# A change to a kernel

A Trainium2 kernel in Tile for eight cores. Each change is traced through the code before it is run; then its result is given, and at the end why.

## The inputs

From the reference program:

~~~python
kernel_name = 'mk_xattn_ffn_d1_seqx_r4_750c02'
~~~

The reference program's inputs, by name, type and shape, before any split over the cores:

~~~text
x: bfloat16 [16, 128, 512]
ctx_2048: bfloat16 [16, 128, 512]
L0_xattn_w_in: bfloat16 [384, 128]
L0_xattn_b_in: bfloat16 [384]
L0_xattn_w_out: bfloat16 [128, 128]
L0_xattn_b_out: bfloat16 [128]
L0_xattn_w_ct: bfloat16 [128, 128]
L0_xattn_b_ct: bfloat16 [128]
L0_ffn_Wr: bfloat16 [16, 512]
L0_ffn_bias: bfloat16 [16]
L0_ffn_Wg: bfloat16 [16, 512, 256]
L0_ffn_Wu: bfloat16 [16, 512, 256]
L0_ffn_Wd: bfloat16 [16, 256, 512]
L0_ffn_sWg: bfloat16 [512, 256]
L0_ffn_sWu: bfloat16 [512, 256]
L0_ffn_sWd: bfloat16 [256, 512]
~~~

## The kernel

This version passes the check below.

~~~python
from contextlib import ExitStack
import numpy as np
import ml_dtypes
import concourse.bass as bass
from concourse import mybir
import concourse.replica_groups as rg
BF = mybir.dt.bfloat16
F32 = mybir.dt.float32
FP16 = mybir.dt.float16
U32 = mybir.dt.uint32
I32 = mybir.dt.int32
AF = mybir.ActivationFunctionType
ALU = mybir.AluOpType
AX = mybir.AxisListType
ET = mybir.EngineType
SH = ("core_a", "core_b", "hbm")
NE = 16
CAP = 56
XW = 256 + CAP
HEADS = ((0, 0), (0, 1), (1, 0), (1, 1), (0, 2), (0, 3), (1, 2), (1, 3))
def input_shard_spec():
    return {"x": (SH, None, None), "ctx_2048": (SH, None, None)}
def _consts():
    c = np.zeros((128, 416), np.float32)
    c[:, 0:128] = np.eye(128)
    p = np.arange(128) % 64
    k = np.arange(64)
    c[:, 128:192] = k[None, :] >= p[:, None]
    c[:, 192:256] = k[None, :] <= p[:, None]
    c[:, 256:272] = np.arange(16)[None, :]
    c[:, 272:400] = np.triu(np.ones((128, 128)), 1)
    for n, (_, i) in enumerate(HEADS):
        c[32 * i:32 * i + 32, 400 + n] = 1
    return c.astype(ml_dtypes.bfloat16)
def _band():
    p, k = np.arange(128)[:, None], np.arange(256)[None, :]
    m = (k >= p) & (k <= p + 128)
    m = np.stack([m & (k >= 64), m, m & (k < 192)], axis=1)
    return np.where(m, 0.0, -1e30).astype(ml_dtypes.bfloat16)
def kernel(tc, ins, outs):
    nc = tc.nc
    out = outs[0]
    x_d, ctx_d = ins["x"], ins["ctx_2048"]
    PS = bass.MemoryType.PSUM
    with (
        tc.tile_pool(name="sb", bufs=1) as sb,
        tc.tile_pool(name="wk", bufs=2) as wk,
        tc.tile_pool(name="ps", bufs=1, space=PS) as ps,
        ExitStack() as stack,
    ):
        pool_a = tc.tile_pool(name="pa", bufs=1, space=PS)
        pa = pool_a.__enter__()
        def big():
            return pa.tile([128, 2, 512], F32, name="big", tag="big", bufs=2)
        def one_bank():
            return PB[0].tile([128, 512], F32, name="ob", tag="ob", bufs=4)
        def acc():
            return ps.tile([128, 2, 512], F32, name="acc", tag="acc", bufs=1)
        def gen(shape=(128, 512), dt=F32):
            return ps.tile(list(shape), dt, name="gen", tag="gen", bufs=2)
        x = [sb.tile([128, 512], BF, name=f"x{b}") for b in range(2)]
        wqp = sb.tile([128, 2, 2, 128], BF, name="wqp")
        rows = sb.tile([1, 384], BF, name="rows")
        w_in = ins["L0_xattn_w_in"]
        with tc.manual_schedule(engines={ET.SP, ET.Activation, ET.DVE}):
            nc.sync.dma_start(out=x[0][:], in_=x_d[0])
            nc.scalar.dma_start(out=rows[:], in_=ins["L0_xattn_b_in"].rearrange("(o n) -> o n", o=1))
            nc.vector.memset(wqp[:], 0.0)
            for i in range(4):
                (nc.scalar if i % 2 else nc.sync).dma_start(out=wqp[32 * i:32 * i + 16], in_=w_in[0:256, :].rearrange("(j a i d) e -> i d j a e", j=2, a=2, i=4)[i])
            nc.scalar.preload_act_table_set("exp_and_others")
        cst = sb.tile([128, 416], BF, name="cst")
        cd = nc.inline_tensor(_consts(), name="cst_blob")
        nc.sync.dma_start(out=cst[:], in_=cd[:, :])
        win = sb.tile([128, 128], BF, name="win")
        nc.sync.dma_start(out=win[:], in_=w_in[256:384, :])
        nc.sync.dma_start(out=x[1][:], in_=x_d[1])
        rbo, rbc, rfb = (sb.tile([1, l], BF, name=n) for n, l in (("rbo", 128), ("rbc", 128), ("rfb", 16)))
        for t, n in ((rbo, "L0_xattn_b_out"), (rbc, "L0_xattn_b_ct"), (rfb, "L0_ffn_bias")):
            nc.sync.dma_start(out=t[:], in_=ins[n].rearrange("(o n) -> o n", o=1))
        wout = sb.tile([128, 128], BF, name="wout")
        nc.sync.dma_start(out=wout[:], in_=ins["L0_xattn_w_out"][:, :])
        wct = sb.tile([128, 128], BF, name="wct")
        nc.sync.dma_start(out=wct[:], in_=ins["L0_xattn_w_ct"][:, :])
        wr = sb.tile([16, 512], BF, name="wr")
        nc.sync.dma_start(out=wr[:], in_=ins["L0_ffn_Wr"][:, :])
        iota = sb.tile([128, 256], FP16, name="iota")
        nc.sync.dma_start(out=iota[:], in_=nc.inline_tensor(np.tile(np.arange(256, dtype=np.float16), (128, 1)), name="iota_blob")[:, :])
        ctx = sb.tile([128, 2, 512], BF, name="ctx")
        nc.sync.dma_start(out=ctx[:], in_=ctx_d.rearrange("b e t -> e b t"))
        wg = [sb.tile([128, 4, 256], BF, name=f"wg{s}") for s in range(NE + 1)]
        wu = [sb.tile([128, 4, 256], BF, name=f"wu{s}") for s in range(NE + 1)]
        wd = [sb.tile([128, 2, 512], BF, name=f"wd{s}") for s in range(NE + 1)]
        for s in range(NE + 1):
            g_d = ins["L0_ffn_sWg"][:, :] if s == 0 else ins["L0_ffn_Wg"][s - 1]
            u_d = ins["L0_ffn_sWu"][:, :] if s == 0 else ins["L0_ffn_Wu"][s - 1]
            d_d = ins["L0_ffn_sWd"][:, :] if s == 0 else ins["L0_ffn_Wd"][s - 1]
            nc.sync.dma_start(out=wg[s][:], in_=g_d.rearrange("(c p) i -> p c i", p=128))
            nc.sync.dma_start(out=wu[s][:], in_=u_d.rearrange("(c p) i -> p c i", p=128))
            nc.sync.dma_start(out=wd[s][:], in_=d_d.rearrange("(c p) h -> p c h", p=128))
        ident = cst[:, 0:128]
        tri = cst[:, 128:256].rearrange("p (a c) -> p a c", a=2)
        iota16 = cst[:, 256:272]
        pre_m = cst[:, 272:400]
        hmask = cst[:, 400:408]
        hot = sb.tile([128, 128], BF, name="hot")
        nc.vector.memset(hot[:], 0.0)
        ones = sb.tile([128, 512], BF, name="ones")
        nc.vector.memset(ones[:], 1.0)
        nhalf = sb.tile([128, 1], F32, name="nhalf")
        nc.vector.memset(nhalf[:], -0.5)
        rpad = sb.tile([1, 8, 32], BF, name="rpad")
        nc.vector.memset(rpad[:], 0.0)
        one = ones[0:1, 0:1]
        xp = [sb.tile([128, 640], BF, name=f"xn{b}") for b in range(2)]
        xn = [t[:, 64:576] for t in xp]
        qqt = [[sb.tile([128, 1280], BF, name=f"qq{b}{k}", tag=f"qq{b}{k}") for k in range(4)] for b in range(2)]
        qq = [[t[:].rearrange("p (h c) -> p h c", h=2) for t in r] for r in qqt]
        vt = [sb.tile([128, 8, 4, 34], BF, name=f"v{b}") for b in range(2)]
        wop = sb.tile([128, 4, 2, 16], BF, name="wop")
        bvp = sb.tile([1, 128], BF, name="bvp")
        for b in range(2):
            for o in (0, 576):
                nc.gpsimd.memset(xp[b][:, o:o + 64], 0.0)
        def prep_qq(b):
            for k in range(4):
                for o in (0, 576):
                    nc.gpsimd.memset(qq[b][k][:, :, o:o + 64], 0.0)
        def prep_vt(b):
            nc.gpsimd.memset(vt[b][:], 0.0)
            for a in range(2):
                nc.gpsimd.memset(vt[b][64 * a:64 * a + 64, :, :, 17 * a + 16:17 * a + 17], 1.0)
        wM = [sb.tile([128, 4, 128], BF, name=f"wM{p}") for p in range(2)]
        bqz = sb.tile([128, 8], BF, name="bqz")
        wv = sb.tile([128, 128], BF, name="wv")
        woT = sb.tile([128, 128], BF, name="woT")
        cols = sb.tile([128, 8], F32, name="cols")
        colc = sb.tile([128, 2], F32, name="colc")
        bvb = sb.tile([128, 1], BF, name="bvb")
        colo = sb.tile([128, 1], F32, name="colo")
        wrT = sb.tile([128, 4, 16], BF, name="wrT")
        x1 = [sb.tile([128, 512], F32, name=f"x1{b}") for b in range(2)]
        xn2 = [sb.tile([128, 512], BF, name=f"xn2{b}") for b in range(2)]
        xT = [sb.tile([128, 4, 128], BF, name=f"xT{b}") for b in range(2)]
        Mh = [sb.tile([128, 16], BF, name=f"Mh{b}") for b in range(2)]
        Gh = [sb.tile([128, 16], BF, name=f"Gh{b}") for b in range(2)]
        Ak = [sb.tile([128, 256], BF, name=f"Ak{b}") for b in range(2)]
        Ss = [sb.tile([128, 256], BF, name=f"Ss{b}") for b in range(2)]
        dg = [sb.tile([128, 2, 128], BF, name=f"dg{b}") for b in range(2)]
        SwT = [sb.tile([128, 2, 128], BF, name=f"SwT{b}") for b in range(2)]
        orow = [sb.tile([1, 2, 16], I32, name=f"orow{b}") for b in range(2)]
        fl = sb.tile([1, 2, 18], F32, name="fl")
        recs = sb.tile([128, 2, 2, 2, 8, 1], F32, name="recs")
        bad = sb.tile([1, 1], I32, name="bad")
        res = [sb.tile([128, 512], BF, name=f"res{b}") for b in range(2)]
        every = sb.tile([128, 8, 2, 512], BF, name="every")
        wt = acc()
        OV, FO, PB = {}, {}, []
        def warm(n):
            for _ in range(n):
                nc.tensor.matmul(wt[:, 0], lhsT=hot[:], rhs=ones[:], start=True, stop=True)
        def heat(b):
            nc.tensor.matmul(OV[b][:, 0, 272:512], lhsT=hot[:], rhs=ones[:, 0:240], start=False, stop=False, skip_group_check=True)
        pb = {}
        def prep_m():
            for p in range(2):
                mp = pb["m", p] = big()
                for z in range(2):
                    i = 2 * p + z
                    r = slice(32 * i, 32 * i + 16)
                    for a in range(2):
                        nc.tensor.matmul(mp[:, z, a * 128:a * 128 + 128], lhsT=wqp[r, 0, a, :], rhs=wqp[r, 1, a, :], start=True, stop=True, tile_position=(32 * i, 0))
        def prep_mc(p):
            dst = wM[p][:].rearrange("p (a z) e -> p z a e", a=2)
            src = pb["m", p][:, :, 0:256].rearrange("p z (a e) -> p z a e", a=2)
            nc.scalar.copy(dst, src) if p else nc.vector.tensor_copy(dst, src)
        def prep_c(k):
            if k == 0:
                pb[0] = gen((128, 128), BF)
                nc.tensor.transpose(pb[0][:], wop[:].rearrange("o i a d -> o (i a d)"), ident)
            elif k == 1:
                nc.scalar.copy(woT[:], pb[0][:])
            elif k == 2:
                cp = pb[1] = gen((128, 2))
                nc.tensor.matmul(cp[:, 0:1], lhsT=bvp[:], rhs=one, start=True, stop=True)
                nc.tensor.matmul(cp[:, 1:2], lhsT=rbc[:], rhs=one, start=True, stop=True)
            elif k == 3:
                nc.scalar.copy(bvb[:], pb[1][:, 0:1])
                nc.scalar.copy(colc[:], pb[1][:])
            elif k == 4:
                cp2 = pb[2] = gen((128, 1))
                nc.tensor.matmul(cp2[:], lhsT=woT[:], rhs=bvb[:], start=True, stop=False)
                nc.tensor.matmul(cp2[:], lhsT=rbo[:], rhs=one, start=False, stop=True)
            elif k == 5:
                nc.scalar.copy(colo[:], pb[2][:])
            elif k == 6:
                tpr = pb[3] = gen((128, 4, 16), BF)
                for c in range(4):
                    nc.tensor.transpose(tpr[:, c], wr[:, c * 128:(c + 1) * 128], ident[0:16, 0:16])
            else:
                nc.scalar.copy(wrT[:], pb[3][:])
        def ln_stats(src):
            st = wk.tile([128, 6], F32, name="st", tag="st")
            nc.vector.bn_stats(st[:], src)
            return st
        def ln_rs(st):
            mv = wk.tile([128, 2], F32, name="mv", tag="mv")
            nc.vector.bn_aggr(mv[:], st[:])
            ve = wk.tile([128, 1], F32, name="ve", tag="ve")
            nc.vector.tensor_scalar(ve[:], mv[:, 1:2], 1e-5, None, op0=ALU.add)
            rs = wk.tile([128, 1], F32, name="rs", tag="rs")
            nc.gpsimd.tensor_tensor(rs[:], ve[:], nhalf[:], op=ALU.pow)
            return mv, rs
        def ln_apply(src, dst, mr):
            nc.vector.tensor_scalar(dst, src, mr[0][:, 0:1], mr[1][:], op0=ALU.subtract, op1=ALU.mult)
        def qq_mm(b, n, p_=None):
            p_ = gen()[:] if p_ is None else p_
            nc.tensor.matmul(p_, lhsT=wM[n // 4][:, n % 4], rhs=xn[b], start=True, stop=True)
            return p_
        def qq_cp(b, n, p_, eng):
            dst, bias = qq[b][n // 2][:, n % 2, 64:576], cols[:, n:n + 1]
            if eng == "A":
                nc.scalar.activation(dst, p_, AF.Identity, bias=bias)
            else:
                nc.vector.tensor_scalar(dst, p_, bias, None, op0=ALU.add)
        def v_mm(b, g):
            pv = gen()
            if g == 0:
                for j in range(4):
                    nc.tensor.matmul(pv[:, j * 128:j * 128 + 128], lhsT=xp[b][:, 64 + j * 128:192 + j * 128], rhs=wv[:], start=True, stop=True)
            else:
                for j in range(5):
                    c0, c1 = (64 if j == 0 else 0), (64 if j == 4 else 128)
                    nc.tensor.matmul(pv[:, j * 128 - 64 + c0:j * 128 - 64 + c1], lhsT=xp[b][:, j * 128:128 + j * 128], rhs=wv[:, c0:c1], start=True, stop=True)
            return pv
        def v_cp(b, g, pv):
            pvv = pv[:].rearrange("p (j a h d) -> p j a h d", j=4, a=2, h=4)
            for a in range(2):
                k = a if g == 0 else 1 - a
                (nc.scalar.copy if a and b == 0 else nc.vector.tensor_copy)(vt[b][64 * a:64 * a + 64, k::2, :, 17 * a:17 * a + 16], pvv[64 * a:64 * a + 64, :, k])
        es, scs = {}, {}
        def S(u):
            b, p, j = u // 8, (u // 4) % 2, u % 4
            sc = scs[u] = big()
            for l in range(2):
                kb = 2 * j + l
                for a in range(2):
                    nc.tensor.matmul(
                        sc[64 * a:64 * a + 64, l, 0:384],
                        lhsT=xp[b][:, 64 + kb * 64:128 + kb * 64],
                        rhs=qq[b][2 * p + a][:, :, kb * 64:kb * 64 + 192],
                        start=True, stop=True, tile_position=(0, 64 * a))
        def X(u):
            e = es[u] = wk.tile([128, 4, 192], BF, name="e", tag="e", bufs=4)
            nc.scalar.activation(e[:].rearrange("p (z l) c -> p z (l c)", z=2), scs[u][:, :, 0:384], AF.Exp, scale=0.25)
        def mask(u):
            ev = es[u][:].rearrange("p l (s c) -> p l s c", s=3)[:, :, 0::2, :]
            (nc.gpsimd if u % 2 and u > 4 else nc.vector).tensor_tensor(ev, ev, tri.unsqueeze(1).to_broadcast([128, 4, 2, 64]), op=ALU.mult)
        def AV(u):
            b, p, j = u // 8, (u // 4) % 2, u % 4
            if u % 8 == 0:
                OV[b] = acc()
            ov = OV[b][:, :, 0:272].rearrange("p i (j z c) -> p i j z c", j=4, z=2)
            first = j == 0
            half, full = ((0, j - 1, 0, 64, 64), (1, j + 1, 128, 0, 64)), ((0, j, 64, 0, 128), (1, j, 0, 0, 128))
            for cs in ((full, half) if j == 0 else (half, full)):
                for z in range(2):
                    for l, q, c0, m0, m in cs:
                        if not 0 <= q < 4:
                            continue
                        nc.tensor.matmul(
                            ov[m0:m0 + m, p, q, z, :],
                            lhsT=es[u][:, 2 * l + z, c0:c0 + m],
                            rhs=vt[b][:, 2 * j + l, 2 * p + z, :],
                            start=first, stop=False,
                            tile_position=(0, m0), skip_group_check=True)
                        first = False
        def tail(b):
            t = {}
            for g in range(2):
                t["on", g] = wk.tile([128, 2, 2, 4, 16], BF, name=f"on{g}", tag=f"on{g}")
            t["st"] = wk.tile([128, 2, 6], F32, name="st2", tag="st2")
            def norm(g):
                ov = OV[b][:, :, 0:272].rearrange("p i (g c) -> p i g c", c=17)[:, :, 8 * g:8 * g + 8, :]
                rec = recs[:, b, g]
                nc.vector.reciprocal(rec, ov[:, :, :, 16:17])
                for k in range(2):
                    nc.vector.tensor_tensor(t["on", g][:, k], ov[:, :, 4 * k:4 * k + 4, 0:16], rec[:, :, 4 * k:4 * k + 4].to_broadcast([128, 2, 4, 16]), op=ALU.mult)
            def trans_mm(h0, h1):
                tp = gen((128, 512), BF)
                for k in range(2 * h0, 2 * h1):
                    nc.tensor.transpose(tp[:, k * 128:(k + 1) * 128], t["on", k // 2][:, k % 2].rearrange("p i g d -> p (i g d)"), ident)
                t["tp", h0] = tp
            def trans_cp(h0, h1, eng="A"):
                c = slice(256 * h0, 256 * h1)
                t["oT", h0] = wk.tile([128, 512], BF, name="oT", tag="oT")
                (nc.scalar.copy if eng == "A" else nc.vector.tensor_copy)(t["oT", h0][:, c], t["tp", h0][:, c])
            def wo_mm(h0, h1):
                c = slice(256 * h0, 256 * h1)
                t["po", h0] = gen()
                nc.tensor.matmul(t["po", h0][:, c], lhsT=woT[:], rhs=t["oT", h0][:, c], start=True, stop=True)
            def wo_cp(h0, h1):
                c = slice(256 * h0, 256 * h1)
                t["y", h0] = wk.tile([128, 512], BF, name="y", tag="y")
                nc.scalar.activation(t["y", h0][:, c], t["po", h0][:, c], AF.Relu, bias=colo[:])
                nc.vector.tensor_tensor(t["y", h0][:, c], t["y", h0][:, c], ctx[:, b, c], op=ALU.mult)
            def wc_mm(h0, h1):
                c = slice(256 * h0, 256 * h1)
                t["pc", h0] = gen()
                nc.tensor.matmul(t["pc", h0][:, c], lhsT=wct[:], rhs=t["y", h0][:, c], start=True, stop=True)
            def wc_cp(h0, h1):
                c = slice(256 * h0, 256 * h1)
                nc.vector.scalar_tensor_tensor(x1[b][:, c], t["pc", h0][:, c], colc[:, 1:2], x[b][:, c], op0=ALU.add, op1=ALU.add)
                for g in range(h0, h1):
                    nc.vector.bn_stats(t["st"][:, g], x1[b][:, 256 * g:256 * g + 256])
            def ln2a():
                t["mr"] = ln_rs(t["st"])
            def ln2b():
                for g in range(2):
                    ln_apply(x1[b][:, g * 256:g * 256 + 256], xn2[b][:, g * 256:g * 256 + 256], t["mr"])
            def xt_mm():
                tp = t["xt"] = gen((128, 4, 128), BF)
                for c in range(4):
                    nc.tensor.transpose(tp[:, c], xn2[b][:, c * 128:(c + 1) * 128], ident)
            def xt_cp():
                nc.vector.tensor_copy(xT[b][:], t["xt"][:])
            def lg_mm():
                pl = t["pl"] = gen((128, 16))
                for c in range(4):
                    nc.tensor.matmul(pl[:], lhsT=xT[b][:, c], rhs=wrT[:, c], start=(c == 0), stop=False)
                nc.tensor.matmul(pl[:], lhsT=ones[0:1, 0:128], rhs=rfb[:], start=False, stop=True)
            def route():
                lg = wk.tile([128, 16], F32, name="lg", tag="lg")
                m8 = wk.tile([128, 8], F32, name="m8", tag="m8")
                nm = wk.tile([128, 1], F32, name="nm", tag="nm")
                ix = wk.tile([128, 8], U32, name="ix", tag="ix")
                ixf = t["ixf"] = wk.tile([128, 2], F32, name="ixf", tag="ixf")
                oh = wk.tile([128, 16], BF, name="oh", tag="oh")
                gt = wk.tile([128, 16], BF, name="gt", tag="gt")
                ex = wk.tile([128, 16], F32, name="ex", tag="ex")
                z = t["z"] = wk.tile([128, 1], F32, name="z", tag="z")
                e2 = t["e2"] = wk.tile([128, 1], F32, name="e2", tag="e2")
                def r3():
                    nc.vector.tensor_scalar(nm[:], m8[:, 0:1], -1.0, None, op0=ALU.mult)
                    nc.scalar.activation(ex[:], lg[:], AF.Exp, bias=nm[:], accum_out=z[:])
                    nc.scalar.activation(e2[:], m8[:, 1:2], AF.Exp, bias=nm[:])
                return [
                    lambda: nc.vector.tensor_copy(lg[:], t["pl"][:]),
                    lambda: nc.vector.max(m8[:], lg[:]),
                    lambda: nc.vector.max_index(ix[:], m8[:], lg[:]),
                    lambda: nc.vector.tensor_copy(ixf[:], ix[:, 0:2]),
                    r3,
                    lambda: nc.vector.tensor_scalar(gt[:], iota16, ixf[:, 0:1], None, op0=ALU.is_gt),
                    lambda: nc.vector.tensor_scalar(oh[:], iota16, ixf[:, 0:1], None, op0=ALU.is_equal),
                    lambda: nc.vector.scalar_tensor_tensor(Gh[b][:], iota16, ixf[:, 1:2], gt[:], op0=ALU.is_gt, op1=ALU.add),
                    lambda: nc.vector.scalar_tensor_tensor(Mh[b][:], iota16, ixf[:, 1:2], oh[:], op0=ALU.is_equal, op1=ALU.add),
                ]
            def weights():
                s = wk.tile([128, 1], F32, name="s", tag="s")
                w12 = t["w12"] = wk.tile([128, 3], F32, name="w12", tag="w12")
                nc.vector.scalar_tensor_tensor(s[:], t["z"][:], 1e-9, t["e2"][:], op0=ALU.mult, op1=ALU.add)
                nc.vector.tensor_scalar(s[:], s[:], 1.0, None, op0=ALU.add)
                nc.vector.reciprocal(w12[:, 2:3], s[:])
                nc.vector.tensor_tensor(w12[:, 1:2], w12[:, 2:3], t["e2"][:], op=ALU.mult)
                nc.vector.tensor_tensor(w12[:, 0:1], w12[:, 2:3], w12[:, 1:2], op=ALU.subtract)
                nc.vector.tensor_scalar(dg[b][:, 0], ident, w12[:, 0:1], None, op0=ALU.mult)
                nc.vector.tensor_scalar(dg[b][:, 1], ident, w12[:, 1:2], None, op0=ALU.mult)
            def slots_mm():
                sp = t["sp"] = gen((128, 64))
                nc.tensor.matmul(sp[:, 0:16], lhsT=ones[:, 0:128], rhs=Gh[b][:], start=True, stop=False)
                nc.tensor.matmul(sp[:, 0:16], lhsT=pre_m, rhs=Mh[b][:], start=False, stop=True)
                nc.tensor.matmul(sp[0:1, 32:48], lhsT=ones[:, 0:1], rhs=Gh[b][:], start=True, stop=True)
                nc.tensor.matmul(sp[0:1, 48:64], lhsT=ones[:, 0:1], rhs=Mh[b][:], start=True, stop=True)
            def slots():
                sl = wk.tile([128, 2], F32, name="sl", tag="sl")
                jk = wk.tile([128, 2, 16], F32, name="jk", tag="jk")
                for k in range(2):
                    nc.vector.scalar_tensor_tensor(jk[:, k], iota16, t["ixf"][:, k:k + 1], t["sp"][:, 0:16], op0=ALU.is_equal, op1=ALU.mult, accum_out=sl[:, k:k + 1])
                nc.vector.tensor_scalar(Ak[b][:], iota[:], sl[:, 0:1], None, op0=ALU.is_equal)
                nc.vector.scalar_tensor_tensor(Ss[b][:], iota[:], sl[:, 1:2], Ak[b][:], op0=ALU.is_equal, op1=ALU.add)
                nc.vector.tensor_copy(orow[b][:], t["sp"][0:1, 32:64].rearrange("p (a c) -> p a c", a=2))
            return locals()
        def swiglu(gv, uv, n):
            th = wk.tile([128, 512], F32, name="th", tag="th", bufs=1)
            a_ = wk.tile([128, 512], F32, name="a_", tag="a_", bufs=1)
            h_ = wk.tile([128, 512], BF, name="h_", tag="h_", bufs=4)
            nc.scalar.activation(th[:, 0:n], gv, AF.Tanh, scale=0.5)
            nc.vector.scalar_tensor_tensor(a_[:, 0:n], th[:, 0:n], 1.0, gv, op0=ALU.add, op1=ALU.mult)
            nc.vector.scalar_tensor_tensor(h_[:, 0:n], a_[:, 0:n], 0.5, uv, op0=ALU.mult, op1=ALU.mult)
            return h_
        def ffn(b):
            xg = [sb.tile([128, 1280], BF, name=f"xg{b}{k}", tag=f"qq{b}{k}")[:, 0:2 * XW].rearrange("p (c t) -> p c t", c=2) for k in range(2)]
            yT = sb.tile([128, 1280], BF, name=f"yT{b}", tag=f"qq{b}2")[:, 0:4 * XW].rearrange("p (c t) -> p c t", c=4)
            for k in range(2):
                nc.gpsimd.memset(xg[k][:, :, 256:XW], 0.0)
            hs = {}
            def gather_mm():
                xb = hs["xg"] = [one_bank(), one_bank()]
                for c in range(4):
                    nc.tensor.matmul(xb[c // 2][:, c % 2 * 256:c % 2 * 256 + 256], lhsT=xn2[b][:, c * 128:(c + 1) * 128], rhs=Ss[b][:], start=True, stop=True)
            def gather_cp():
                for k in range(2):
                    (nc.scalar.copy if k else nc.vector.tensor_copy)(xg[k][:, :, 0:256], hs["xg"][k][:].rearrange("p (c t) -> p c t", c=2))
            def shared_up():
                gu = hs["gs"] = one_bank()
                for gm, (w, m) in enumerate(((wg, 0), (wg, 1), (wu, 0), (wu, 1))):
                    for c in range(4):
                        nc.tensor.matmul(gu[:, gm * 128:gm * 128 + 128], lhsT=w[0][:, c, m * 128:(m + 1) * 128], rhs=xT[b][:, c], start=(c == 0), stop=(c == 3))
            def shared_act():
                hs["sh"] = swiglu(hs["gs"][:, 0:256], hs["gs"][:, 256:512], 256)
            def shared_dn():
                if not FO:
                    FO[0] = acc()
                for m in range(2):
                    nc.tensor.matmul(FO[0][:, b], lhsT=hs["sh"][:, m * 128:m * 128 + 128], rhs=wd[0][:, m], start=(m == 0), stop=False)
            def off(eng, e):
                if e % 4 == 0:
                    _, hs[eng] = nc.values_load_multi_w_load_instructions(
                        orow[b][0:1, 0, e:e + 4], engines=[eng], min_val=0, max_val=256,
                        skip_runtime_bounds_check_because="each offset is a prefix sum of 256 one-hot entries")
                return hs[eng][e % 4]
            def up(q):
                gu = one_bank()
                for k in range(2):
                    e = 2 * q + k
                    r = off(ET.PE, e)
                    for gm, (w, m) in enumerate(((wg, 0), (wg, 1), (wu, 0), (wu, 1))):
                        o = (4 * (gm // 2) + 2 * k + m) * CAP
                        for c in range(4):
                            nc.tensor.matmul(gu[:, o:o + CAP], lhsT=w[e + 1][:, c, m * 128:(m + 1) * 128], rhs=xg[c // 2][:, c % 2, bass.ds(r, CAP)], start=(c == 0), stop=(c == 3))
                hs[q] = swiglu(gu[:, 0:4 * CAP], gu[:, 4 * CAP:8 * CAP], 4 * CAP)
            def dn(q):
                yp = gen((128, 2, 4, CAP))
                for k in range(2):
                    e = 2 * q + k
                    for c in range(4):
                        for m in range(2):
                            nc.tensor.matmul(yp[:, k, c], lhsT=wd[e + 1][:, m, c * 128:(c + 1) * 128], rhs=hs[q][:, (2 * k + m) * CAP:(2 * k + m + 1) * CAP], start=(m == 0), stop=(m == 1))
                for k in range(2):
                    r = off(ET.Activation, 2 * q + k)
                    nc.scalar.copy(yT[:, :, bass.ds(r, CAP)], yp[:, k])
            def swt_mm():
                p_ = hs["sw"] = gen((128, 2, 128))
                for c in range(2):
                    for k, S_ in ((0, Ak), (1, Ss)):
                        nc.tensor.matmul(p_[:, c], lhsT=S_[b][:, c * 128:(c + 1) * 128], rhs=dg[b][:, k], start=(k == 0), stop=(k == 1))
            def swt_cp():
                nc.vector.tensor_copy(SwT[b][:], hs["sw"][:])
            def fin_t(c):
                tp = gen((128, 512), BF)
                for k in range(4):
                    nc.tensor.transpose(tp[:, k * 128:(k + 1) * 128], yT[:, k, c * 128:(c + 1) * 128], ident)
                y_ = hs["y", c] = wk.tile([128, 512], BF, name="y_", tag="y_", bufs=2)
                nc.vector.tensor_copy(y_[:], tp[:])
            def fin_c(c):
                nc.tensor.matmul(FO[0][:, b], lhsT=SwT[b][:, c], rhs=hs["y", c][:], start=False, stop=(c == 1))
                if c:
                    nc.vector.tensor_tensor(res[b][:], FO[0][:, b], x1[b][:], op=ALU.add)
            def U(*qs):
                for q in qs:
                    up(q)
            def D(*qs):
                for q in qs:
                    dn(q)
            return locals()
        hsg = {}
        def guard():
            rv = recs[:].rearrange("p b g i h o -> p (b g i h o)")
            lo = wk.tile([128, 64], F32, name="lo", tag="lo", bufs=1)
            nok = wk.tile([128, 2], F32, name="nok", tag="nok", bufs=1)
            nokb = wk.tile([128, 1], BF, name="nokb", tag="nokb", bufs=1)
            nc.vector.tensor_scalar(lo[:], rv, 1e25, None, op0=ALU.is_le)
            nc.vector.scalar_tensor_tensor(lo[:], rv, 1e-25, lo[:], op0=ALU.is_ge, op1=ALU.mult, accum_out=nok[:, 0:1])
            nc.vector.tensor_copy(nokb[:], nok[:, 0:1])
            hsg["nok"] = nokb
        def guard_c(b):
            nc.vector.scalar_tensor_tensor(fl[:, b, 0:16], orow[b][:, 1], float(CAP), ones[0:1, 0:16], op0=ALU.is_le, op1=ALU.mult, accum_out=fl[:, b, 16:17])
        def guard_mm():
            hsg["pn"] = gen((1, 1))
            nc.tensor.matmul(hsg["pn"][:], lhsT=hsg["nok"][:], rhs=ones[:, 0:1], start=True, stop=True)
        def guard_f():
            nc.vector.tensor_tensor(fl[:, 0, 17:18], fl[:, 0, 16:17], fl[:, 1, 16:17], op=ALU.mult)
            nc.vector.scalar_tensor_tensor(fl[:, 1, 17:18], hsg["pn"][:], 8192.0, fl[:, 0, 17:18], op0=ALU.is_equal, op1=ALU.mult)
            nc.vector.tensor_scalar(bad[:], fl[:, 1, 17:18], 255.5, None, op0=ALU.is_lt)
        def slow():
            def tmp(k, dt, *shape):
                t = sb.tile([128, 1280 if dt == BF else 640], dt, name=f"tmp{k}", tag=f"qq{k}")
                v = t[:, 0:int(np.prod(shape))]
                return v.rearrange("p (a c) -> p a c", a=shape[0]) if len(shape) == 2 else v
            band = tmp("10", BF, 3, 256)
            nc.sync.dma_start(out=band, in_=nc.inline_tensor(_band(), name="band_blob")[:, :, :])
            wm = []
            for b in range(2):
                T = tail(b)
                pv = [one_bank(), one_bank()]
                vv = tmp("11", BF, 5, 128)
                for w in range(5):
                    nc.tensor.matmul(pv[w // 4][:, w % 4 * 128:w % 4 * 128 + 128], lhsT=xp[b][:, w * 128:w * 128 + 128], rhs=wv[:], start=True, stop=True)
                nc.vector.tensor_copy(vv[:, 0:4], pv[0][:].rearrange("p (w c) -> p w c", w=4))
                nc.vector.tensor_copy(vv[:, 4], pv[1][:, 0:128])
                for n, (a, i) in enumerate(HEADS):
                    qh = tmp("12", BF, 512)
                    nc.vector.tensor_scalar(qh, qq_mm(b, n), cols[:, n:n + 1], None, op0=ALU.add)
                    for j in range(4):
                        sc = gen((128, 256))
                        nc.tensor.matmul(sc[:], lhsT=qh[:, j * 128:j * 128 + 128], rhs=xp[b][:, j * 128:j * 128 + 256], start=True, stop=True)
                        sm = tmp("13", F32, 256)
                        nc.vector.tensor_tensor(sm, sc[:], band[:, (0, 1, 1, 2)[j]], op=ALU.add)
                        c4 = wk.tile([128, 4], F32, name="c4", tag="c4")
                        nc.vector.reduce_max(c4[:, 0:1], sm, axis=AX.X)
                        nc.vector.tensor_scalar(c4[:, 1:2], c4[:, 0:1], -0.25, None, op0=ALU.mult)
                        eq = tmp("00", BF, 256)
                        nc.scalar.activation(eq, sm, AF.Exp, bias=c4[:, 1:2], scale=0.25, accum_out=c4[:, 2:3])
                        nc.vector.reciprocal(c4[:, 3:4], c4[:, 2:3])
                        tp = gen((128, 2, 128), BF)
                        for w in range(2):
                            nc.tensor.transpose(tp[:, w], eq[:, w * 128:w * 128 + 128], ident)
                        eT = tmp("01", BF, 2, 128)
                        nc.scalar.copy(eT, tp[:])
                        po = gen((128, 16))
                        for w in range(2):
                            nc.tensor.matmul(po[:], lhsT=eT[:, w], rhs=vv[:, j + w, a * 64 + i * 16:a * 64 + i * 16 + 16], start=(w == 0), stop=(w == 1))
                        on = T["t"]["on", j // 2][:, j % 2].rearrange("p i g d -> p (i g d)")
                        nc.vector.tensor_scalar(on[:, i * 32 + a * 16:i * 32 + a * 16 + 16], po[:], c4[:, 3:4], None, op0=ALU.mult)
                for f in ("trans_mm", "trans_cp", "wo_mm", "wo_cp", "wc_mm", "wc_cp"):
                    T[f](0, 2)
                for f in ("ln2a", "ln2b", "xt_mm", "xt_cp", "lg_mm"):
                    T[f]()
                for f in T["route"]():
                    f()
                T["weights"]()
                m2 = wk.tile([128, 2, 16], F32, name="m2", tag="m2")
                for k, c in ((0, 2), (1, 1)):
                    nc.vector.tensor_scalar(m2[:, k], iota16, T["t"]["ixf"][:, k:k + 1], T["t"]["w12"][:, c:c + 1], op0=ALU.is_equal, op1=ALU.mult)
                nc.vector.tensor_tensor(m2[:, 0], m2[:, 0], m2[:, 1], op=ALU.add)
                wm.append(m2)
            for s in range(NE + 1):
                gu = [one_bank(), one_bank()]
                for k, w in ((0, wg), (1, wu)):
                    for m in range(2):
                        for b in range(2):
                            for c in range(4):
                                nc.tensor.matmul(gu[k][:, m * 256 + b * 128:m * 256 + b * 128 + 128], lhsT=w[s][:, c, m * 128:(m + 1) * 128], rhs=xT[b][:, c], start=(c == 0), stop=(c == 3))
                h_ = swiglu(*(g[:] for g in gu), 512)
                for b in range(2):
                    yp = gen()
                    for m in range(2):
                        nc.tensor.matmul(yp[:], lhsT=h_[:, m * 256 + b * 128:m * 256 + b * 128 + 128], rhs=wd[s][:, m], start=(m == 0), stop=(m == 1))
                    nc.vector.scalar_tensor_tensor(x1[b][:], yp[:], wm[b][:, 0, s - 1:s] if s else 1.0, x1[b][:], op0=ALU.mult, op1=ALU.add)
            for b in range(2):
                nc.gpsimd.tensor_copy(res[b][:], x1[b][:])
        with tc.manual_schedule(engines={ET.PE, ET.Activation, ET.DVE, ET.Pool}):
            warm(5)
            prep_qq(0)
            prep_qq(1)
            st0 = ln_stats(x[0][:])
            mr0 = ln_rs(st0)
            prep_vt(0)
            prep_vt(1)
            nc.vector.tensor_copy(rpad[:, :, 0:16], rows[:, 0:128].rearrange("p (h d) -> p h d", h=8))
            prep_m()
            cp = gen((128, 2))
            for a in range(2):
                nc.tensor.matmul(cp[:, a:a + 1], lhsT=rpad[:, 4 * a:4 * a + 4, :], rhs=one, start=True, stop=True)
            warm(2)
            for p in range(2):
                nc.vector.tensor_tensor(bqz[:, 4 * p:4 * p + 4].rearrange("p (a z) -> p a z", a=2), cp[:].unsqueeze(2).to_broadcast([128, 2, 2]), hmask[:, 4 * p:4 * p + 4].rearrange("p (a z) -> p a z", a=2), op=ALU.mult)
            ln_apply(x[0][:], xn[0], mr0)
            prep_mc(0)
            prep_mc(1)
            cb = gen((128, 8))
            for m in range(8):
                nc.tensor.matmul(cb[:, m:m + 1], lhsT=wqp[:, 1, HEADS[m][0], :], rhs=bqz[:, m:m + 1], start=True, stop=True)
            nc.vector.tensor_copy(cols[:], cb[:])
            box = {}
            box["st"] = ln_stats(x[1][:])
            tpv = gen((128, 128), BF)
            nc.tensor.transpose(tpv[:], win[:], ident)
            nc.scalar.copy(wv[:], tpv[:])
            qa, qb = big(), big()
            for n in range(4):
                qq_mm(0, n, (qa, qb)[n // 2][:, n % 2])
            for n in range(4):
                qq_cp(0, n, (qa, qb)[n // 2][:, n % 2], "VVAA"[n])
            wt2 = acc()
            for n in range(4, 6):
                qq_mm(0, n, wt2[:, n % 2])
            q67 = [qq_mm(0, n) for n in (6, 7)]
            S(0)
            S(1)
            for n in range(4, 6):
                qq_cp(0, n, wt2[:, n % 2], "V")
            box["mr"] = ln_rs(box["st"])
            nc.gpsimd.tensor_copy(wop[:], wout[:].rearrange("o (a i d) -> o i a d", a=2, i=4))
            nc.gpsimd.tensor_copy(bvp[:].rearrange("o (i a d) -> o i a d", a=2, i=4), rows[:, 256:384].rearrange("o (a i d) -> o i a d", a=2, i=4))
            pe, pre, post = {}, {}, {}
            def at(d, u, f, *a):
                d.setdefault(u, []).append(lambda: f(*a))
            T0, T1 = tail(0), tail(1)
            at(post, 0, qq_cp, 0, 6, q67[0], "V")
            at(post, 0, qq_cp, 0, 7, q67[1], "A")
            for g in range(2):
                at(pe, 0, lambda g=g: box.__setitem__(("v", g), v_mm(0, g)))
                at(post, 1, lambda g=g: v_cp(0, g, box["v", g]))
            at(post, 1, lambda: ln_apply(x[1][:], xn[1], box["mr"]))
            for n in range(8):
                at(pe, 2 + n, lambda n=n: box.__setitem__(n, qq_mm(1, n)))
                at(post, 3 + n, lambda n=n: qq_cp(1, n, box[n], "AVAVAVAV"[n]))
            for g in range(2):
                at(pe, 6 + g, lambda g=g: box.__setitem__((1, g), v_mm(1, g)))
                at(post, 7 + g, lambda g=g: v_cp(1, g, box[1, g]))
            for k, u in ((0, 1), (2, 1), (4, 2), (6, 3)):
                at(pe, u, prep_c, k)
                at(post, u + 1, prep_c, k + 1)
            for g in range(2):
                at(post, 9, T0["norm"], g)
            at(pe, 10, T0["trans_mm"], 0, 2)
            at(post, 11, T0["trans_cp"], 0, 2, "V")
            at(pe, 11, T0["wo_mm"], 0, 2)
            at(post, 12, T0["wo_cp"], 0, 2)
            at(pe, 12, T0["wc_mm"], 0, 2)
            at(post, 13, T0["wc_cp"], 0, 2)
            at(post, 13, T0["ln2a"])
            at(post, 14, T0["ln2b"])
            at(pe, 14, T0["xt_mm"])
            at(post, 15, T0["xt_cp"])
            at(pe, 15, T0["lg_mm"])
            def go(d, u):
                for f in d.get(u, []):
                    f()
            for u in range(16):
                go(pre, u)
                X(u)
                mask(u)
                go(post, u)
                if u + 2 < 16:
                    S(u + 2)
                if u:
                    AV(u - 1)
                go(pe, u)
                if u >= 9:
                    heat((u - 1) // 8)
            AV(15)
            pool_a.__exit__(None, None, None)
            PB.append(stack.enter_context(tc.tile_pool(name="pb", bufs=1, space=PS)))
            F0 = ffn(0)
            r0 = T0["route"]()
            for f in r0:
                f()
            F0["shared_up"]()
            T1["norm"](0)
            T0["slots_mm"]()
            T1["trans_mm"](0, 1)
            T1["trans_cp"](0, 1)
            T0["slots"]()
            T1["wo_mm"](0, 1)
            F0["gather_mm"]()
            T1["norm"](1)
            F0["gather_cp"]()
            T1["wo_cp"](0, 1)
            T1["trans_mm"](1, 2)
            T1["trans_cp"](1, 2)
            F0["shared_act"]()
            F0["U"](0)
            T1["wc_mm"](0, 1)
            T1["wo_mm"](1, 2)
            T1["wc_cp"](0, 1)
            T1["wo_cp"](1, 2)
            F0["U"](1)
            T1["wc_mm"](1, 2)
            F0["shared_dn"]()
            T1["wc_cp"](1, 2)
            T1["ln2a"]()
            F0["U"](2)
            T1["ln2b"]()
            F0["D"](0)
            T1["xt_mm"]()
            T1["xt_cp"]()
            F0["U"](3)
            T1["lg_mm"]()
            for f in T1["route"]():
                f()
            F0["D"](1)
            F0["U"](4)
            T1["slots_mm"]()
            F0["D"](2)
            T1["slots"]()
            F1 = ffn(1)
            F0["U"](5)
            F1["gather_mm"]()
            F1["gather_cp"]()
            F0["D"](3)
            T0["weights"]()
            F0["U"](6)
            F1["shared_up"]()
            F0["D"](4)
            F0["swt_mm"]()
            F0["swt_cp"]()
            F1["shared_act"]()
            F0["U"](7)
            F0["D"](5)
            F1["shared_dn"]()
            F1["U"](0)
            F0["D"](6)
            F1["U"](1)
            F0["fin_t"](0)
            F0["D"](7)
            F1["U"](2)
            F0["fin_c"](0)
            F0["fin_t"](1)
            F1["D"](0)
            F0["fin_c"](1)
            F1["U"](3)
            F1["D"](1)
            T1["weights"]()
            F1["U"](4)
            F1["swt_mm"]()
            F1["swt_cp"]()
            F1["D"](2)
            guard()
            guard_c(0)
            F1["U"](5)
            F1["D"](3)
            guard_c(1)
            F1["U"](6)
            guard_mm()
            F1["D"](4)
            guard_f()
            F1["U"](7)
            F1["D"](5, 6)
            F1["fin_t"](0)
            F1["D"](7)
            F1["fin_c"](0)
            F1["fin_t"](1)
            F1["fin_c"](1)
            flag = nc.values_load(bad[0:1, 0:1], min_val=0, max_val=1, skip_runtime_bounds_check_because="the comparison that wrote it gives 0 or 1")
        with tc.If(flag != 0):
            slow()
        pid = nc.sync.partition_id()
        with tc.collective(replica_groups=[list(range(8))], shared_outs=[every[:]], sems=2) as cc:
            for arm in tc.SwitchCoreId(n=128, engines=[ET.Pool]):
                rank = arm.logical % 8
                dst = rg.PhysicalAddress.from_phys(rg.logical_to_physical_core_id(arm.logical - rank))
                dmask = rg.get_dma_mask_from_physical(arm.pa.phys, dst.phys)
                for b in range(2):
                    cc.remote_dma(every[:, rank, b], res[b][:], remote_sem=cc.sems[b], pid=dst.pnc, routing_id=dst.rid, dma_engine_mask=dmask)
                if rank == 0:
                    n = sum(bin(rg.get_dma_mask_from_physical(rg.logical_to_physical_core_id(arm.logical + r), dst.phys)).count("1") for r in range(8))
                    for b in range(2):
                        cc.wait_inc(cc.sems[b], n, acquire=[every[:, :, b]])
        with tc.If(pid == 0):
            ov = out.rearrange("(r b) e t -> b e r t", b=2)
            for b in range(2):
                nc.sync.dma_start(out=ov[b], in_=every[:, :, b])
~~~

## The check

Each version is built for the chip and then run in the instruction-level simulator with its race detector on. The run must end, and the outputs must be finite and agree with the reference within bounds. A version can fail by a data race, a semaphore race, a deadlock, NaN or inf, wrong values, a read of memory that it has not written, or a refusal by the build. The simulator fills memory that was never written with NaN and refuses most reads of bytes that still belong to an earlier tile. Tile gives a tile its slot at its first write; tiles of one tag take their slots in the order in which the code first writes them, while other ready work may be reordered; a deadlock over slots is found when the kernel is built.

## Change 1, to the kernel above

~~~diff
--- before.py
+++ after.py
@@ -29,8 +29,8 @@
     c[:, 192:256] = k[None, :] <= p[:, None]
     c[:, 256:272] = np.arange(16)[None, :]
     c[:, 272:400] = np.triu(np.ones((128, 128)), 1)
-    for n, (_, i) in enumerate(HEADS):
-        c[32 * i:32 * i + 32, 400 + n] = 1
+    for n, (a, i) in enumerate(HEADS):
+        c[64 * a + 16 * i:64 * a + 16 * i + 16, 400 + n] = 1
     return c.astype(ml_dtypes.bfloat16)
 def _band():
     p, k = np.arange(128)[:, None], np.arange(256)[None, :]
@@ -59,21 +59,15 @@
         def gen(shape=(128, 512), dt=F32):
             return ps.tile(list(shape), dt, name="gen", tag="gen", bufs=2)
         x = [sb.tile([128, 512], BF, name=f"x{b}") for b in range(2)]
-        wqp = sb.tile([128, 2, 2, 128], BF, name="wqp")
+        win = sb.tile([128, 3, 128], BF, name="win")
+        cst = sb.tile([128, 416], BF, name="cst")
         rows = sb.tile([1, 384], BF, name="rows")
-        w_in = ins["L0_xattn_w_in"]
-        with tc.manual_schedule(engines={ET.SP, ET.Activation, ET.DVE}):
+        with tc.manual_schedule(engines={ET.SP}):
             nc.sync.dma_start(out=x[0][:], in_=x_d[0])
-            nc.scalar.dma_start(out=rows[:], in_=ins["L0_xattn_b_in"].rearrange("(o n) -> o n", o=1))
-            nc.vector.memset(wqp[:], 0.0)
-            for i in range(4):
-                (nc.scalar if i % 2 else nc.sync).dma_start(out=wqp[32 * i:32 * i + 16], in_=w_in[0:256, :].rearrange("(j a i d) e -> i d j a e", j=2, a=2, i=4)[i])
-            nc.scalar.preload_act_table_set("exp_and_others")
-        cst = sb.tile([128, 416], BF, name="cst")
-        cd = nc.inline_tensor(_consts(), name="cst_blob")
-        nc.sync.dma_start(out=cst[:], in_=cd[:, :])
-        win = sb.tile([128, 128], BF, name="win")
-        nc.sync.dma_start(out=win[:], in_=w_in[256:384, :])
+            nc.sync.dma_start(out=win[:], in_=ins["L0_xattn_w_in"].rearrange("(j p) e -> p j e", j=3))
+            nc.sync.dma_start(out=cst[:], in_=nc.inline_tensor(_consts(), name="cst_blob")[:, :])
+            nc.sync.dma_start(out=rows[:], in_=ins["L0_xattn_b_in"].rearrange("(o n) -> o n", o=1))
+        nc.scalar.preload_act_table_set("exp_and_others")
         nc.sync.dma_start(out=x[1][:], in_=x_d[1])
         rbo, rbc, rfb = (sb.tile([1, l], BF, name=n) for n, l in (("rbo", 128), ("rbc", 128), ("rfb", 16)))
         for t, n in ((rbo, "L0_xattn_b_out"), (rbc, "L0_xattn_b_ct"), (rfb, "L0_ffn_bias")):
@@ -109,8 +103,8 @@
         nc.vector.memset(ones[:], 1.0)
         nhalf = sb.tile([128, 1], F32, name="nhalf")
         nc.vector.memset(nhalf[:], -0.5)
-        rpad = sb.tile([1, 8, 32], BF, name="rpad")
-        nc.vector.memset(rpad[:], 0.0)
+        wqz = [sb.tile([128, 4, 128], BF, name=f"wqz{p}") for p in range(2)]
+        hmf = sb.tile([128, 4], F32, name="hmf")
         one = ones[0:1, 0:1]
         xp = [sb.tile([128, 640], BF, name=f"xn{b}") for b in range(2)]
         xn = [t[:, 64:576] for t in xp]
@@ -162,18 +156,17 @@
         def heat(b):
             nc.tensor.matmul(OV[b][:, 0, 272:512], lhsT=hot[:], rhs=ones[:, 0:240], start=False, stop=False, skip_group_check=True)
         pb = {}
-        def prep_m():
-            for p in range(2):
-                mp = pb["m", p] = big()
-                for z in range(2):
-                    i = 2 * p + z
-                    r = slice(32 * i, 32 * i + 16)
-                    for a in range(2):
-                        nc.tensor.matmul(mp[:, z, a * 128:a * 128 + 128], lhsT=wqp[r, 0, a, :], rhs=wqp[r, 1, a, :], start=True, stop=True, tile_position=(32 * i, 0))
+        def prep_z():
+            nc.vector.tensor_copy(hmf[:], hmask[:, 4:8])
+            nc.vector.tensor_tensor(wqz[0][:], win[:, 0].unsqueeze(1).to_broadcast([128, 4, 128]), hmask[:, 0:4].unsqueeze(2).to_broadcast([128, 4, 128]), op=ALU.mult)
+            for n in range(4):
+                nc.scalar.activation(wqz[1][:, n], win[:, 0], AF.Copy, scale=hmf[:, n:n + 1])
+        def prep_m(p):
+            pb["m", p] = gen((128, 4, 128))
+            for n in range(4):
+                nc.tensor.matmul(pb["m", p][:, n], lhsT=wqz[p][:, n], rhs=win[:, 1], start=True, stop=True)
         def prep_mc(p):
-            dst = wM[p][:].rearrange("p (a z) e -> p z a e", a=2)
-            src = pb["m", p][:, :, 0:256].rearrange("p z (a e) -> p z a e", a=2)
-            nc.scalar.copy(dst, src) if p else nc.vector.tensor_copy(dst, src)
+            (nc.scalar.copy if p else nc.vector.tensor_copy)(wM[p][:], pb["m", p][:])
         def prep_c(k):
             if k == 0:
                 pb[0] = gen((128, 128), BF)
@@ -557,25 +550,23 @@
             mr0 = ln_rs(st0)
             prep_vt(0)
             prep_vt(1)
-            nc.vector.tensor_copy(rpad[:, :, 0:16], rows[:, 0:128].rearrange("p (h d) -> p h d", h=8))
-            prep_m()
-            cp = gen((128, 2))
-            for a in range(2):
-                nc.tensor.matmul(cp[:, a:a + 1], lhsT=rpad[:, 4 * a:4 * a + 4, :], rhs=one, start=True, stop=True)
+            prep_z()
+            prep_m(0)
+            prep_m(1)
             warm(2)
-            for p in range(2):
-                nc.vector.tensor_tensor(bqz[:, 4 * p:4 * p + 4].rearrange("p (a z) -> p a z", a=2), cp[:].unsqueeze(2).to_broadcast([128, 2, 2]), hmask[:, 4 * p:4 * p + 4].rearrange("p (a z) -> p a z", a=2), op=ALU.mult)
+            prep_mc(0)
             ln_apply(x[0][:], xn[0], mr0)
-            prep_mc(0)
             prep_mc(1)
+            cp = gen((128, 1))
+            nc.tensor.matmul(cp[:], lhsT=rows[:, 0:128], rhs=one, start=True, stop=True)
+            nc.vector.tensor_tensor(bqz[:], cp[:].to_broadcast([128, 8]), hmask, op=ALU.mult)
             cb = gen((128, 8))
-            for m in range(8):
-                nc.tensor.matmul(cb[:, m:m + 1], lhsT=wqp[:, 1, HEADS[m][0], :], rhs=bqz[:, m:m + 1], start=True, stop=True)
+            nc.tensor.matmul(cb[:], lhsT=win[:, 1], rhs=bqz[:], start=True, stop=True)
             nc.vector.tensor_copy(cols[:], cb[:])
             box = {}
             box["st"] = ln_stats(x[1][:])
             tpv = gen((128, 128), BF)
-            nc.tensor.transpose(tpv[:], win[:], ident)
+            nc.tensor.transpose(tpv[:], win[:, 2], ident)
             nc.scalar.copy(wv[:], tpv[:])
             qa, qb = big(), big()
             for n in range(4):
~~~

### Trace

1. Hunks in order.
 - `_consts`: columns 400..407 get ones on rows `64a+16i .. +16` instead of `32i .. +32`.
 - Loads: `wqp` goes; `win` becomes `[128, 3, 128]`; `cst` and `rows` move to SP; the manual block covers SP alone; `preload_act_table_set` now stands outside it.
 - Tiles: `rpad` goes; `wqz[0..1]` `[128, 4, 128]` BF and `hmf` `[128, 4]` F32 arrive.
 - Helpers: `prep_z` is new; `prep_m(p)` writes a `gen` bank instead of a `big`; `prep_mc(p)` is a flat copy.
 - Main block: one matmul for `cp`, one DVE multiply for `bqz`, one matmul for `cb`; the transpose takes `win[:, 2]`.

2. Does the row order of the mask match the new load? `rearrange("(j p) e -> p j e", j=3)` puts w_in row 128j+p at partition p, slot j. The old view `(j a i d)` with j=2, a=2, i=4 makes d=16, so head (a,i) of Q is row 64a+16i+d, and of K is 128 more. In `win`, both sit at partition 64a+16i+d, in slots 0 and 1. The mask rows are exactly `64 * a + 16 * i` to +16. For n=0 (0,0): 0..15. For n=2 (1,0): 64..79. For n=7 (1,3): 112..127. The eight ranges cover 128 rows once. V rows 256..383 are slot 2, which `nc.tensor.transpose(tpv[:], win[:, 2], ident)` takes.

3. Does `wM[p][:, n]` still hold head 4p+n? Formerly `(a z)` index 2a+z held head a, i=2p+z, and HEADS[4p+2a+z] is (a, 2p+z): index 1 of p=0 is (0,1), index 2 is (1,0), index 3 of p=1 is (1,3). Now `wqz[0]` uses `hmask[:, 0:4]` and `wqz[1]` uses `hmf`, copied from `hmask[:, 4:8]`, so slot n is head 4p+n. The product lhsT.T @ rhs gives sum over rows of Q[row,e1]·mask·K[row,e2], which is the sixteen-row sum plus zeros. `win` is fully written by its DMA, so no NaN is multiplied by zero. Multiplication by 1.0 is exact in BF16. `qq_mm` reads `wM[n // 4][:, n % 4]`, unchanged.

4. Biases. `cp` is `rows[:, 0:128]` transposed by a one-row matmul: partition p holds b_q[p], the same order 64a+16i+d. `bqz[:, n]` = cp·hmask[:, n]. `cb[e, n]` = sum over p of K[p,e]·bqz[p,n]. The old form picked `HEADS[m][0]` for a; the mask now picks it. `cols[:, n]` keeps its meaning for `qq_cp` and `slow`. `rows[:, 256:384]` is still read by Pool for `bvp`, and the whole row is loaded.

5. Are the operands legal?
 - `gen((128, 4, 128))` F32 is 2048 bytes, one bank; each matmul writes 128 columns inside it. Four `start=True` matmuls in one bank clear each other's written-bits, but by the Trainium skill's PSUM page only bits are cleared, not data, and none of these four accumulates later. They are complete singles.
 - The DVE multiply for `wqz[0]` has two SBUF inputs, both starting at partition 0, broadcast to `[128, 4, 128]`; the two-quadrant hang does not apply. The `bqz` multiply has one PSUM input (`cp`) and one SBUF input, within the limit of one tensor input from PSUM.
 - `nc.scalar.activation(wqz[1][:, n], win[:, 0], AF.Copy, scale=hmf[:, n:n + 1])`: a `[128,1]` pointer scale, F32, in SBUF. The Trainium skill's ScalarE page allows scale as a per-partition pointer, and copy is a filler function in every set. Whether the builder treats Copy with a pointer scale specially is not printed; a refusal there would rest on something unseen. No bias is given.
 - Matmul operands are BF on both sides, K=128 or 1.

6. Do the slots of `gen` (bufs=2) cycle? PE order is warm(5), m0 (slot 0), m1 (slot 1), warm(2), cp, cb, tpv, then q6 and q7.
 - cp is third and needs m0 released by `prep_mc(0)` on DVE. DVE order there is stats, aggr, tensor_scalar, hmf copy, wqz[0] multiply, prep_mc(0), ln_apply, bqz. The mc(0) copy waits only for PE m0, which waits only for wqz[0] earlier on DVE.
 - cb is fourth and needs m1 released by `prep_mc(1)` on ACT. ACT runs four activations, then that copy; the activations need `hmf`, before any DVE wait on PE.
 - cb also reads `bqz`, which needs cp, earlier on PE.
 - tpv needs cp's last reader, the bqz multiply. q6 needs the cols copy; q7 needs the `wv` copy on ACT. All of these precede their waiters, and none waits on q6 or q7.
 No circle forms.

7. `big` and `acc`. `prep_m` no longer takes `big`, so qa and qb are its first two tiles; S(0) is third and waits for `qq_cp(0, 0..1)` on DVE, S(1) for n=2,3 on ACT. Those copies are issued before in program order and need only qa, qb and `cols`. `wt2 = acc()` follows the last write of `wt`, `warm(2)`, as PE meets it. PSUM remains 4 + 2 + 2 = 8 banks.

8. Do the new names have writers before readers? `win`, `cst` and `rows` are each filled by one SP DMA; `hmf` by the DVE copy that opens `prep_z`; `wqz[0]` by one multiply over all four slots; `wqz[1]` by four activations, n=0..3. `prep_m(p)` comes after `prep_z()` in the code, so Tile sees the dependencies. `cst` is now declared above its use in `ident` and `hmask`. Remaining uses of `wqp`, `rpad`, `w_in` and `cd`: none are left in the changed text. `pb["m", p]` is read only by `prep_mc`.

9. Schedule blocks. The SP block issues four DMAs; no other engine's instruction is inside it. The table preload is an ACT instruction with no data; its place changes timing only, since the Trainium skill says a load is put before every activation that needs one. SBUF: minus 1024 (wqp), 256 (old win), 512 (rpad); plus 768, 2048 and a small `hmf`: about 1 KiB of growth, with the large tiles (weights 104448 bytes, `every` 16384, `qq` 20480) leaving wide room.

10. Weighing: heads, masks, biases and the V slot agree index by index, slots release in order, and each tile is written before it is read. The riskiest new access is the third `gen` tile `cp` over the bank of m0, closed by `prep_mc(0)` standing before the bqz multiply on DVE. The residual doubt is Copy with a pointer scale. The forecast is a pass.

Verdict before the run: it passes the check (chance of passing: 89 in 100).

### Result

The version passed the check.

## Why change 1 passed

A near version read memory that it had not written, or went out of bounds:

~~~text
concourse.bass_interp.WorkerFailure: Worker process crashed during simulation: 1 (exit code 1), 2 (exit code 1), 3 (exit code 1), 4 (exit code 1), 5 (exit code 1), 6 (exit code 1), 7 (exit code 1), 8 (exit code 1)
Worker 1 raised ValueError: wqp_108: access pattern [[16384, 4], [128, 64], [1, 128]] at element offset 0, with 2-byte elements, spans bytes [0, 16384) of each partition, counted from the tensor's first byte there, but the tensor's bytes there are [0, 1024). On trn2 a run past the end does not wrap into the next partition: it lands on whatever is allocated after the tensor in the same one. Keep the access inside the tensor, or allocate one tensor that covers the whole range
[cut]
~~~

From that version to this one (the hunks that bear on the fault; 4 others are left out):

~~~diff
--- before.py
+++ after.py
@@ -60,18 +60,13 @@
             return ps.tile(list(shape), dt, name="gen", tag="gen", bufs=2)
         x = [sb.tile([128, 512], BF, name=f"x{b}") for b in range(2)]
-        wqp = sb.tile([128, 2, 2, 128], BF, name="wqp")
+        win = sb.tile([128, 3, 128], BF, name="win")
+        cst = sb.tile([128, 416], BF, name="cst")
         rows = sb.tile([1, 384], BF, name="rows")
-        w_in = ins["L0_xattn_w_in"]
         with tc.manual_schedule(engines={ET.SP}):
             nc.sync.dma_start(out=x[0][:], in_=x_d[0])
-            nc.vector.memset(wqp[:], 0.0)
-            nc.sync.dma_start(out=wqp[:].rearrange("(i q) j a e -> i q (j a) e", i=4)[:, 0:16], in_=w_in[0:256, :].rearrange("(c i d) e -> i d c e", c=4, i=4))
+            nc.sync.dma_start(out=win[:], in_=ins["L0_xattn_w_in"].rearrange("(j p) e -> p j e", j=3))
+            nc.sync.dma_start(out=cst[:], in_=nc.inline_tensor(_consts(), name="cst_blob")[:, :])
             nc.sync.dma_start(out=rows[:], in_=ins["L0_xattn_b_in"].rearrange("(o n) -> o n", o=1))
         nc.scalar.preload_act_table_set("exp_and_others")
-        cst = sb.tile([128, 416], BF, name="cst")
-        cd = nc.inline_tensor(_consts(), name="cst_blob")
-        nc.sync.dma_start(out=cst[:], in_=cd[:, :])
-        win = sb.tile([128, 128], BF, name="win")
-        nc.sync.dma_start(out=win[:], in_=w_in[256:384, :])
         nc.sync.dma_start(out=x[1][:], in_=x_d[1])
         rbo, rbc, rfb = (sb.tile([1, l], BF, name=n) for n, l in (("rbo", 128), ("rbc", 128), ("rfb", 16)))
~~~

The place most easily broken is the Q/K weight load. The near version filled a padded `wqp` with one DMA whose destination was `wqp[:].rearrange("(i q) j a e -> i q (j a) e", i=4)[:, 0:16]`. That splits the partitions over two dims, and the message shows the result: `[[16384, 4], [128, 64], [1, 128]]`. Dim 0 has only four entries; q and (j a) have merged into 64 steps of 128 elements along one partition, 64 × 128 × 2 = 16384 bytes, against a tensor of 1024 bytes there. The message gives the deciding rule: a run past the end does not wrap into the next partition. Partitions come from dim 0 alone, and later steps run on inside the same partition.

This version's only new SBUF load is `out=win[:]` with `"(j p) e -> p j e"`: the blocking is done on the DRAM side, and the destination is 128 partitions by 3 × 128 elements. The padding is no longer needed, because heads are separated by the mask rows `64 * a + 16 * i`, which match row 64a+16i+d of that load, and the products run over all 128 rows. The starting kernel kept `wqp` but was safe with four DMAs, each to `wqp[32 * i:32 * i + 16]`, one plain partition range.

On a chip. No chip run of this version is shown, and a pass in the simulator leaves that open.

The trace in hindsight. The forecast was right. Steps 2 to 4 decided it: load rows, mask rows and HEADS order agree, and step 8 gives every new tile a writer. Step 2 describes the `win` view correctly but never asks whether its destination keeps partitions in dim 0, the point on which the near version fell.

Step 9's "about 1 KiB of growth" holds. Recounted per partition: 768 + 2048 + 16 = 2832 added, 1024 + 256 + 512 = 1792 removed, so 1040 bytes. One detail of step 1 is false: `cst` does not move to SP, since `nc.sync` loaded it before as well; it only moves into the manual block, and of the two only `rows` changes queue. Nothing in the forecast rests on that.

The pass settles step 5's doubt: the build takes `AF.Copy` with `scale=hmf[:, n:n + 1]`. Step 9's wide SBUF room rested on a partial sum.

To carry over. When a change reshapes the SBUF side of a DMA, check that only dim 0 of the resulting pattern steps partitions and that the later dims stay within the tile's bytes per partition; put the blocking on the DRAM side.
